# A change to a kernel

A Trainium2 kernel in raw Bass. Each change is traced through the code before it is run; then its result is given, and at the end why.

## The inputs

From the reference program:

~~~python
kernel_name = 'mk_adj_resnorm_d2_adj_r2_60d248'
~~~

The reference program's inputs, by name, type and shape:

~~~text
x: float32 [32, 256, 128]
adj: float32 [32, 256, 256]
L0_gnn_w_se: float32 [3, 128]
L0_gnn_b_se: float32 [3]
L0_gnn_conv1_w: float32 [128, 128, 1]
L0_gnn_bn1_g: float32 [128]
L0_gnn_bn1_b: float32 [128]
L0_gnn_bn1_m: float32 [128]
L0_gnn_bn1_v: float32 [128]
L0_gnn_conv2_w: float32 [128, 128, 17]
L0_gnn_bn2_g: float32 [128]
L0_gnn_bn2_b: float32 [128]
L0_gnn_bn2_m: float32 [128]
L0_gnn_bn2_v: float32 [128]
L0_gnn_w_msg: float32 [128, 128]
L0_gnn_b_msg: float32 [128]
L0_gnn_w_ih: float32 [384, 256]
L0_gnn_b_ih: float32 [384]
L0_gnn_w_hh: float32 [384, 128]
L0_gnn_b_hh: float32 [384]
L1_gnn_eps: float32 [1]
L1_gnn_W1: float32 [128, 256]
L1_gnn_b1: float32 [256]
L1_gnn_W2: float32 [256, 128]
L1_gnn_b2: float32 [128]
~~~

## The kernel

This version passes the check below. Parts that the changes do not touch are left out, as marked.

~~~python
import concourse.bass as bass
from concourse import mybir
from contextlib import ExitStack
import numpy as np
B, N, D = 32, 256, 128
TAPS = 17
HID = 256
NSE = 3
EPS = 1e-5
GB = 4
GROUPS = B // GB
P = 128
PAR = N // P
T = N // PAR
PAIRS = GB // 2
COLS = GB * N
PC = COLS // PAIRS
BLK = PC // P
PAD = (TAPS // 2) // PAR
TL = T + 2 * PAD
NM, NP_, NR = (TAPS + 1) // 2, (TAPS + 1) // 2, TAPS // 2
# ... lines 22 to 30 left out
NFACT = NSE + 2
QW = 32
MSGW = P + 4
MSG_BANKS = ((0, 3), (3, 6), (6, 8))
def laid_out(a):
# ... lines 36 to 40 left out
    vec = np.stack(bn + list(f["L0_gnn_b_ih"].reshape(3, P)) + list(f["L0_gnn_b_hh"].reshape(3, P))
                   + list(f["L1_gnn_b1"].reshape(2, P)) + [np.repeat(f["L1_gnn_eps"], P)], axis=1)
    o["first"] = np.concatenate([vec, f["L0_gnn_conv1_w"][:, :, 0].T], axis=1)
    o["conv2"] = f["L0_gnn_conv2_w"].transpose(1, 2, 0)
# ... lines 45 to 54 stand in the diff
    fp32 = mybir.dt.float32
# ... lines 56 to 59 left out
    adj_v = t["adj"].rearrange("g m b r q n -> g m (b r q n)")
    out_v = out.rearrange("(g h b) (t r) d -> g h t b (r d)", h=PAIRS, b=GB // PAIRS, r=PAR)
    ctx = ExitStack()
    with ctx:
        def sb(name, shape, dt=fp32):
            return ctx.enter_context(nc.sbuf_tensor(name, shape, dt))
        def sem(name):
            return ctx.enter_context(nc.semaphore(name))
        ident_w = sb("ident_w", [P, P])
        ident = ident_w[:, :]
# ... lines 70 to 84 stand in the diff
        bn = sb("bn", [P, 6])
        gbias = sb("gbias", [P, 4])
        minus_half = sb("minus_half", [P, BLK])
# ... lines 88 to 92 left out
        xv = [sb(f"xv{i}", [P, COLS]) for i in range(2)]
        xh = [sb(f"xh{i}", [P, COLS], f32r) for i in range(2)]
        xl = [sb(f"xl{i}", [P, COLS], f32r) for i in range(2)]
        fact = sb("fact", [P, PAR * GB, 2, NFACT])
# ... lines 97 to 108 stand in the diff
        dv = sb("dv", [P, 2, GB, TL])
        sth = sb("sth", [P, 3, GB, TL], f32r)
        stl = sb("stl", [P, 3, GB, TL], f32r)
        usum = sb("usum", [P, GB, PAR, T])
        pre = usum
        xch = sb("xch", [P, GB, PAR, T], f32r)
        xcl = sb("xcl", [P, GB, PAR, T], f32r)
        gbuf = sb("gbuf", [P, 3, PAIRS, PC])
        tr, tz, ghn = (gbuf[:, i, :, :] for i in range(3))
        gwork = sb("gwork", [P, 2, PAIRS, PC])
        nn, xw = gwork[:, 0, :, :], gwork[:, 1, :, :]
# ... lines 120 to 126 stand in the diff
        hid = tail[:, 0:HID // P * COLS].rearrange("p (h f n) -> p h f n", h=PAIRS, f=HID // P)
        ot = tail[:, HID // P * COLS:].rearrange("p (h k d) -> p h k d", h=PAIRS, k=BLK)
# ... lines 129 to 131 left out
        fb = [ctx.enter_context(nc.psum_tensor(f"front{i}", [P, PC], fp32)) for i in range(2)]
        bb = [ctx.enter_context(nc.psum_tensor(f"back{i}", [P, PC], fp32)) for i in range(3)]
        cb = [ctx.enter_context(nc.psum_tensor(f"conv{i}", [P, PC], fp32)) for i in range(3)]
        count = {}
        def stage(name, per_group):
            count[name] = (sem(name), per_group)
            return name
        X_LOADED = stage("x_loaded", 16)
        ADJ_LOADED = stage("adj_loaded", 16)
        STORED = [stage(f"out{h}_stored", 16) for h in range(PAIRS)]
# ... lines 142 to 151 left out
        PRE_READY = stage("pre_ready", 2)
# ... lines 153 to 159 stand in the diff
        FHI_READY = stage("factors_high_ready", 1)
        FLO_READY = stage("factors_low_ready", 1)
# ... lines 162 to 177 stand in the diff
        R_FULL = stage("gate_r_full", 2)
# ... lines 179 to 192 left out
        STATS = [stage(f"stats{k}_ready", 2) for k in (1, 2)]
# ... lines 194 to 202 stand in the diff
        W1_FULL = stage("w1_full", 4)
        HID_READY = stage("hid_ready", 4)
        W2_FULL = stage("w2_full", 2)
        V_READY = stage("v_ready", 2)
        OT_READY = stage("out_ready", 2)
        consts_loaded = sem("consts_loaded")
        first_loaded = sem("first_loaded")
        x_pair0_loaded = sem("x_pair0_loaded")
# ... lines 211 to 216 stand in the diff
        bn_var_ready = sem("bn_var_ready")
        bn_rsqrt_ready = sem("bn_rsqrt_ready")
        bn_ready = sem("bn_ready")
        prep_chain = sem("prep_chain")
        tap_sums = sem("tap_sums")
        w_high = sem("w_high")
        w_low = sem("w_low")
        def wait(eng, name, g, j):
            s, per = count[name]
            v = g * per + j
            if not (isinstance(v, int) and v <= 0):
                eng.wait_ge(s, v)
        def done(ins, name):
            s, per = count[name]
            ins.then_inc(s, 16 if per == 16 else 1)
        def blocks(ap):
            return ap.rearrange("p (k c) -> p k c", c=P)
        def msg_bank(k):
# ... lines 235 to 241 stand in the diff
            return ap.bitcast(fp32)
        def cols(h):
            return slice(h * PC, (h + 1) * PC)
        WHOLE = "whole"
        LAST_ITEMS = ((0, WHOLE), (1, 0), (1, 1))
        def halved(c):
            return c in (0, 1)
        def item(h, c):
            return h + (c if halved(c) else 0)
        def part(c):
            return slice(c * N, (c + 1) * N) if halved(c) else slice(0, PC)
        def part_cols(h, c):
            return slice(h * PC + part(c).start, h * PC + part(c).stop)
        def part_blocks(c):
            return range(c * BLK // 2, (c + 1) * BLK // 2) if halved(c) else range(BLK)
# ... lines 257 to 264 left out
        def bank(kind, h, c, k=0):
            if c is None:
                n = {"gate": 4 * h + k, "y": Y_TILE + h, "agg": AGG_TILE + h, "hid": HID_TILE + 2 * h + k,
                     "out": OUT_TILE + h}[kind]
                return bb[n % 3][:, part(c)]
            return LAST_BANKS[LAST_TILES.index((kind, item(h, c), k)) % 8][:, part(c)]
# ... lines 271 to 279 left out
        block = ctx.enter_context(nc.Block())
        @block.sync
# ... lines 282 to 289 stand in the diff
                dst = out_v[g, h, :, c:c + 1, :] if halved(c) else out_v[g, h, :, :, :]
                done(sp.dma_start(dst, ot[:, h, q, :].rearrange("p (b r) d -> p b (r d)", r=PAR)), STORED[h])
            def prologue():
                sp.dma_start(first_w[:, :], t["first"]).then_inc(first_loaded, 16)
                sp.dma_start(xv[0][:, cols(0)], x_v[0, :, cols(0)]).then_inc(x_pair0_loaded, 16)
# ... lines 295 to 316 stand in the diff
                wait(sp, STORED[0], g, 16)
                wait(sp, STORED[1], g, 32)
            run(sp, prologue, steady, last)
        @block.gpsimd
        def _(pool):
# ... lines 322 to 328 left out
            def rsqrt(k, g, h, c=None):
                q = slice(part_blocks(c).start, part_blocks(c).stop)
                wait(pool, VE[k], g, item(h, c) + 1)
                done(pool.tensor_tensor(rstd[:, k, h, q], rstd[:, k, h, q], minus_half[:, q], ALU.pow), RSTD[k])
            def residual(g, u, h, c=None):
# ... lines 334 to 359 stand in the diff
                pool.memset(three[:, :], 3.0)
                pool.memset(h1[:, :, :, :], 0.0).then_inc(pads_zeroed, 1)
                pool.memset(dv[:, :, :, :], 0.0).then_inc(pads_zeroed, 1)
                pool.memset(full(facthl[:, :, :, :]), 0.0).then_inc(factors_set, 1)
                pool.memset(fact[:, :, :, :], 1.0).then_inc(factors_set, 1)
                pool.wait_ge(exponent_set, 1)
                pool.wait_ge(bn_var_ready, 1)
                pool.tensor_tensor(rs[:, :], rs[:, :], minus_half[:, 0:2], ALU.pow).then_inc(bn_rsqrt_ready, 1)
# ... lines 368 to 398 stand in the diff
                rsqrt(0, g, 0, WHOLE)
# ... lines 400 to 407 stand in the diff
        @block.scalar
        def _(act):
            def high(dst, src, name):
                done(act.activation(dst, src, ACT.Copy), name)
# ... lines 412 to 415 left out
            def h1_out(g, h):
# ... lines 417 to 420 left out
                done(act.activation(h1[:, 2 * h:2 * h + 2, :, PAD:PAD + T].rearrange("p b r t -> p (b r) t"),
                                    blocks(cb[h][:, :]), ACT.Relu, bias=bn[:, 2:3], scale=bn[:, 0:1]), H1_READY)
            def factors_out(g):
                wait(act, FT_FULL, g, 1)
                done(act.activation(factT[:, :, :].rearrange("p s n -> p (s n)"), fb[0][:, :], ACT.Copy), FT_READY)
            def exps(g, b):
# ... lines 427 to 445 stand in the diff
            def gates(g, h, c=None):
                wait(act, HN_FULL, g, item(h, c) + 1)
                done(act.activation(ghn[:, h, part(c)], bank("gate", h, c, 1), ACT.Identity,
                                    bias=gbias[:, 2:3], scale=0.5), GHN_READY)
                wait(act, R_FULL, g, item(h, c) + 1)
                done(act.activation(tr[:, h, part(c)], bank("gate", h, c, 0), ACT.Tanh,
                                    bias=gbias[:, 0:1], scale=0.5), TR_READY)
                wait(act, Z_FULL, g, item(h, c) + 1)
                done(act.activation(tz[:, h, part(c)], bank("gate", h, c, 2), ACT.Tanh,
                                    bias=gbias[:, 1:2], scale=0.5), TZ_READY)
                wait(act, TZ_READY, g, item(h, c) + 1)
                done(act.activation(xw[:, h, part(c)], tz[:, h, part(c)], ACT.Identity, bias=three[:, 0:1]), XW_READY)
                act.activation(tz[:, h, part(c)], tz[:, h, part(c)], ACT.Identity, bias=one[:, 0:1], scale=-1.0)
                wait(act, T2_READY, g, item(h, c) + 1)
# ... lines 460 to 463 left out
            def h_high(g, h, c=None):
                wait(act, AGG_FULL, g, item(h, c) + 1)
                high(hh[:, h, part(c)], bank("agg", h, c), HH_READY)
            def hidden(g, h, c=None):
                for f in range(2):
                    wait(act, W1_FULL, g, 2 * item(h, c) + f + 1)
                    done(act.activation(hid[:, h, f, part(c)], bank("hid", h, c, f), ACT.Relu,
                                        bias=vec[:, B1 + f:B1 + f + 1]), HID_READY)
            def prologue():
# ... lines 473 to 485 left out
                for k in (3, 6):
                    act.wait_ge(tap_sums, k // 3 + 1)
# ... lines 488 to 503 stand in the diff
                xconv_high(0, 0)
                nmp_high(0, 0)
# ... lines 506 to 525 stand in the diff
                h_high(gb, 1)
# ... lines 527 to 537 stand in the diff
                nmp_high(gm, 0)
# ... lines 539 to 557 stand in the diff
                    hidden(g, h, c)
            run(act, prologue, steady, last)
        @block.vector
        def _(dve):
            def low(dst, src, hi, name):
                done(dve.tensor_tensor(dst, src, full(hi), ALU.subtract), name)
# ... lines 564 to 566 left out
            def split(g, st):
                src = (h1[:, :, 1, :], dv[:, 0, :, :], dv[:, 1, :, :])[st]
                if st == 0:
                    wait(dve, H1_READY, g, 2)
                else:
                    wait(dve, DV_READY, g, st)
                wait(dve, CONV_FULL[st], g - 1, 1)
# ... lines 574 to 589 stand in the diff
            def factors(g):
                wait(dve, S_READY, g, 3)
                s = fact[:, :, 0, 1:1 + NSE]
                done(dve.scalar_tensor_tensor(halfsq[:, :, :], s, -0.5, s, ALU.mult, ALU.mult), SSQ_READY)
# ... lines 594 to 600 left out
                done(dve.tensor_copy(sides(0, 0), fact[:, :, :, :]), FHI_READY)
                wait(dve, FHI_READY, g, 1)
# ... lines 603 to 615 stand in the diff
            def shared_sum(g, u, par):
                wait(dve, CONV_FULL[0], g, 1)
                xs = xv[u][:, :].rearrange("p (b r t) -> p b r t", b=GB, r=PAR)
                m = cb[0][:, :].rearrange("p (b t) -> p b t", t=T)
# ... lines 620 to 631 left out
            def gates(g, u, h, c=None):
                wait(dve, GHN_READY, g, item(h, c) + 1)
                wait(dve, TR_READY, g, item(h, c) + 1)
                done(dve.scalar_tensor_tensor(ghn[:, h, part(c)], tr[:, h, part(c)], 1.0, ghn[:, h, part(c)],
                                              ALU.add, ALU.mult), T1_READY)
                wait(dve, IN_FULL, g, item(h, c) + 1)
                wait(dve, T1_READY, g, item(h, c) + 1)
                done(dve.tensor_tensor(ghn[:, h, part(c)], bank("gate", h, c, 3), ghn[:, h, part(c)], ALU.add), T2_READY)
            def gates_end(g, h, c=None):
                wait(dve, N_READY, g, item(h, c) + 1)
                done(dve.tensor_tensor(tr[:, h, part(c)], tz[:, h, part(c)], nn[:, h, part(c)], ALU.mult), F_READY)
                wait(dve, XWX_READY, g, item(h, c) + 1)
                wait(dve, F_READY, g, item(h, c) + 1)
                done(dve.tensor_tensor(tr[:, h, part(c)], tr[:, h, part(c)], xw[:, h, part(c)], ALU.add), Y2_READY)
            def norm_stats(k, g, h, c, src):
                q0, q1 = part_blocks(c).start, part_blocks(c).stop
# ... lines 648 to 651 left out
                wait(dve, STATS[k], g, item(h, c) + 1)
                done(dve.tensor_scalar(rstd[:, k, h, q0:q1], stats[:, k, h, q0:q1, 2], 1.0 / D, (4 * EPS, EPS)[k],
                                       ALU.mult, ALU.add), VE[k])
            def norm_apply(k, g, h, c, src, dst, ready):
                wait(dve, RSTD[k], g, item(h, c) + 1)
# ... lines 657 to 660 left out
            def y_block(h, c):
                tile, q0 = bank("y", h, c), part_blocks(c).start
                return lambda a, b: tile[:, (a - q0) * P:(b - q0) * P]
            def out_block(h):
                return lambda a, b: ot[:, h, a:b, :].rearrange("p q d -> p (q d)")
            def y_stats(g, h, c=None):
                wait(dve, Y_FULL, g, item(h, c) + 1)
# ... lines 668 to 684 stand in the diff
                norm_apply(1, g, h, c, out_block(h), lambda q: ot[:, h, q, :], OT_READY)
            def prologue():
                n = [0]
                def link(ins):
                    n[0] += 1
                    ins.then_inc(prep_chain, 1)
                    dve.wait_ge(prep_chain, n[0])
                def w_low_part(dst, src, hi, k):
                    dve.wait_ge(w_high, k)
                    dve.tensor_tensor(dst, src, full(hi), ALU.subtract).then_inc(w_low, 1)
                dve.wait_ge(first_loaded, 16)
                dve.tensor_scalar(rs[:, 0:1], vec[:, BN1_V:BN1_V + 1], EPS, None, ALU.add)
                dve.tensor_scalar(rs[:, 1:2], vec[:, BN2_V:BN2_V + 1], EPS, None, ALU.add).then_inc(bn_var_ready, 1)
                w_low_part(wl[:, 0, :], c1raw, wh[:, 0, :], 1)
                dve.wait_ge(bn_rsqrt_ready, 1)
                for k in range(2):
# ... lines 701 to 703 left out
                    ins = dve.tensor_tensor(bn[:, c + 2:c + 3], vec[:, 4 * k + 1:4 * k + 2], bn[:, c + 1:c + 2], ALU.subtract)
                ins.then_inc(bn_ready, 1)
# ... lines 706 to 708 left out
                link(dve.tensor_tensor(gbias[:, 0:3], vec[:, BIH:BIH + 3], vec[:, BHH:BHH + 3], ALU.add))
                link(dve.tensor_scalar(gbias[:, 0:2], gbias[:, 0:2], 0.5, None, ALU.mult))
                dve.tensor_scalar(gbias[:, 2:3], vec[:, BHH + 2:BHH + 3], 0.5, None, ALU.mult)
# ... lines 712 to 717 stand in the diff
                    ins = dve.tensor_tensor(msum[:, k:k + n, :], c2raw[:, 2 * k:2 * (k + n):2, :],
                                            c2raw[:, 2 * k + 1:2 * (k + n):2, :], ALU.add)
                    if n < 3:
                        ins = dve.tensor_copy(msum[:, NM - 1, :], c2raw[:, TAPS - 1, :])
                    ins.then_inc(tap_sums, 1)
                w_low_part(wl[:, S_M:S_M + 3, :], msum[:, 0:3, :], wh[:, S_M:S_M + 3, :], 2)
                split(0, 0)
# ... lines 725 to 748 stand in the diff
                w_low_part(w1l[:, :], w1raw, w1h[:, :], 8)
                nmp_low(0, 0)
                nmp_low(0, 1)
                split(1, 0)
                xconv_low(0, 0)
                pre_sum(0, 1)
                split(1, 1)
                xconv_low(0, 1)
# ... lines 757 to 766 stand in the diff
                gates(gb, 1 - u, 1)
                y_stats(gb, 0)
# ... lines 769 to 801 stand in the diff
                    xconv_low(gm, 1)
                    nmp_low(gm, 1)
                    out_apply(gb, 1)
            def last(g, u):
# ... lines 806 to 808 left out
                y_stats(g, 0, WHOLE)
                gates_end(g, 1, 0)
                gates(g, u, 1, 1)
                y_apply(g, 0, WHOLE)
# ... lines 813 to 823 stand in the diff
                out_stats(g, 1, 0)
                out_stats(g, 1, 1)
                for h, c in LAST_ITEMS:
                    out_apply(g, h, c)
            run(dve, prologue, steady, last)
        @block.tensor
        def _(pe):
            def products(bank, terms, first=True, last=True):
                todo = [(a, b) for (ah, al, bh, bl) in terms for (a, b) in ((ah, bh), (ah, bl), (al, bh))]
                for k, (a, b) in enumerate(todo):
                    ins = pe.matmul(bank, a, b, start=first and k == 0, stop=last and k == len(todo) - 1)
                return ins
# ... lines 836 to 838 left out
            def taps(g, st, k0, k1):
                n = (NM, NP_, NR)[st]
                if k0 == 0:
                    wait(pe, ST_READY[st], g, 1)
                    if st == 2:
                        wait(pe, S_READY, g, 3)
                    else:
                        wait(pe, H1_READY, g, st + 1)
                bank = cb[st][:, :].rearrange("p (b t) -> p b t", t=T)
                for k in range(k0, k1):
                    ins = products(bank, [weights("MAB"[st], k) + (sth[:, st, :, k:k + T], stl[:, st, :, k:k + T])],
                                   first=k == 0, last=k == n - 1)
                if k1 == n:
                    done(ins, CONV_FULL[st])
            def conv1(g, u, h):
                wait(pe, U_READY, g - 1, 2) if h == 0 else wait(pe, XSUM_READY, g - 1, 1)
                wait(pe, XL_READY, g, h + 1)
# ... lines 856 to 873 stand in the diff
                        o = (s * PAR + r) * P
                        ins = pe.transpose(fb[0][:, o:o + P], full(a), ident)
                done(ins, FT_FULL)
            def distances(g, b):
# ... lines 878 to 881 left out
                k = slice(b * QW, (b + 1) * QW)
                for rm in range(PAR):
                    ins = pe.matmul(fb[b % 2][:, rm * N:(rm + 1) * N], factT[k, 0, rm * P:(rm + 1) * P],
                                    factT[k, 1, :], start=True, stop=True)
# ... lines 886 to 899 stand in the diff
# ... lines 900 to 902 left out
                r, hn, z, inn = (bank("gate", h, c, k) for k in range(4))
# ... lines 904 to 910 left out
                if i == 0:
                    wait(pe, V_READY, g - 1, 2)
# ... lines 913 to 926 left out
            def y_transpose(g, h, c=None):
# ... lines 928 to 933 left out
# ... lines 934 to 950 stand in the diff
                    if c is None:
                        wait(pe, ((XN_READY, HL_READY), (HL_READY, HID_READY))[h][f], g, 2 - f)
                    else:
                        wait(pe, ((GHN_READY, TZ_READY), (T2_READY, XN_READY), (HL_READY, HL_READY))[i][f], g,
                             ((3, 3), (3, 2), (1, 2))[i][f])
                    wait(pe, HL_READY, g, i + 1)
                    done(products(bank("hid", h, c, f),
                                  [(w1h[:, f * P:(f + 1) * P], w1l[:, f * P:(f + 1) * P],
                                    hh[:, h, part(c)], hl[:, h, part(c)])]), W1_FULL)
            def mlp2(g, h, c=None):
                i = item(h, c)
# ... lines 962 to 971 stand in the diff
# ... lines 972 to 975 left out
                taps(0, M, 0, 3)
# ... lines 977 to 982 stand in the diff
                pe.wait_ge(w_low, 5)
                taps(0, A, 0, 2)
# ... lines 985 to 998 left out
                taps(0, B_, 4, 5)
                conv1(1, 1, 1)
                nmp(0, 1)
                taps(0, B_, 5, NR)
# ... lines 1003 to 1010 stand in the diff
                y_transpose(gb, 0)
                taps(gm, M, 7, NM)
                taps(gm, A, 0, 3)
                y_transpose(gb, 1)
# ... lines 1015 to 1024 stand in the diff
                taps(gm, B_, 1, 2)
                mlp1(gb, 1)
                mlp2(gb, 0)
                taps(gm, B_, 2, 3)
# ... lines 1029 to 1040 left out
            def last(g, u):
                gates(g, u, 0, WHOLE)
                gates(g, u, 1, 0)
                y_transpose(g, 0, WHOLE)
                gates(g, u, 1, 1)
# ... lines 1046 to 1052 stand in the diff
                mlp1(g, 1, 1)
# ... lines 1054 to 1074 left out
~~~

## The check

Each version is built for the chip and then run in the instruction-level simulator with its race detector on. The run must end, and the outputs must be finite and agree with the reference within bounds. A version can fail by a data race, a semaphore race, a deadlock, NaN or inf, wrong values, a read of memory that it has not written, or a refusal by the build. The simulator fills memory that was never written with NaN and refuses most reads of bytes that still belong to an earlier tile.

## Change 1, to the kernel above

~~~diff
--- before.py
+++ after.py
@@ -45,10 +45,11 @@
     ih = f["L0_gnn_w_ih"].reshape(3, P, 2, P).transpose(3, 2, 0, 1)
     hh = f["L0_gnn_w_hh"].reshape(3, P, P).transpose(2, 0, 1)
     o["gates"] = np.concatenate([hh, ih[:, 1], ih[:, 0]], axis=1)
-    o["later"] = np.concatenate([f["L0_gnn_w_msg"].T, f["L0_gnn_w_se"].T, np.zeros((P, 1), np.float32),
-                                 np.tile(f["L0_gnn_b_se"], (P, 1)), np.zeros((P, 1), np.float32), f["L1_gnn_W1"],
-                                 f["L1_gnn_W2"].reshape(2, P, D).transpose(1, 0, 2).reshape(P, 2 * D),
-                                 np.tile(f["L0_gnn_b_msg"], (P, 1)), np.tile(f["L1_gnn_b2"], (P, 1))], axis=1)
+    o["later"] = np.concatenate([f["L0_gnn_w_msg"].T, f["L0_gnn_w_se"].T, np.zeros((P, 1), np.float32), f["L1_gnn_W1"],
+                                 f["L1_gnn_W2"].reshape(2, P, D).transpose(1, 0, 2).reshape(P, 2 * D)], axis=1)
+    brow = np.concatenate([f["L0_gnn_b_msg"], f["L0_gnn_b_se"], np.zeros((1,), np.float32)])
+    row = np.concatenate([np.tile(brow, 3), np.tile(f["L1_gnn_b2"], BLK)])
+    o["rows"] = np.concatenate([np.array([[0.0], [-1.0]], np.float32), np.tile(row, (2, 1))], axis=1)
     o["consts"] = np.eye(P, dtype=np.float32)
     return {n: np.ascontiguousarray(v) for n, v in o.items()}
 def gnn_kernel(nc, t, out):
@@ -70,15 +71,15 @@
         first_w = sb("first_w", [P, NVEC + P])
         vec = first_w[:, 0:NVEC]
         c1raw = first_w[:, NVEC:NVEC + P]
-        W1_AT = MSGW + 4
+        W1_AT = MSGW
         W2_AT = W1_AT + HID
-        later_w = sb("later_w", [P, W2_AT + 2 * D + 2 * P])
+        later_w = sb("later_w", [P, W2_AT + 2 * D])
         wmsg_se = later_w[:, 0:MSGW]
-        bse = later_w[:, MSGW:MSGW + NSE]
         w1raw = later_w[:, W1_AT:W1_AT + HID]
         w2 = later_w[:, W2_AT:W2_AT + 2 * D].rearrange("p (f d) -> p f d", d=D)
-        bmsg = later_w[:, W2_AT + 2 * D:W2_AT + 2 * D + P]
-        b2bc = later_w[:, W2_AT + 2 * D + P:W2_AT + 2 * D + 2 * P]
+        rows = sb("rows", [2, 1 + 3 * MSGW + PC])
+        brow = sb("brow", [2, 3 * MSGW + PC], f32r)
+        ones = sb("ones", [2, P], f32r)
         rs = sb("rs", [P, 2])
         one = sb("one", [P, 1])
         three = sb("three", [P, 1])
@@ -97,12 +98,9 @@
         halfsq = sb("halfsq", [P, PAR * GB, NSE])
         facthl = sb("facthl", [P, 2, PAR * GB, QW], f32r)
         factT = sb("factT", [P, 2, N], f32r)
-        msgh = sb("msgh", [P, PAIRS, BLK, D], f32r)
-        msgl = sb("msgl", [P, PAIRS, BLK, D], f32r)
-        adjT = sb("adjT", [P, GB, PAR, N])
+        msg = sb("msg", [P, PAR, GB, D])
+        adjT = [sb(f"adjT{i}", [P, GB, PAR, N]) for i in range(2)]
         amat = sb("amat", [P, GB, PAR, N])
-        mh = sb("mh", [P, GB, PAR, N], f32r)
-        ml = sb("ml", [P, GB, PAR, N], f32r)
         nmph = sb("nmph", [P, COLS], f32r)
         nmpl = sb("nmpl", [P, COLS], f32r)
         h1 = sb("h1", [P, GB, PAR, TL])
@@ -120,7 +118,6 @@
         stats = sb("stats", [P, 2, PAIRS, BLK, 3])
         rstd = sb("rstd", [P, 2, PAIRS, BLK])
         xn = sb("xn", [P, PAIRS, BLK, D])
-        msg = xn
         hh = sb("hh", [P, PAIRS, PC], f32r)
         hl = sb("hl", [P, PAIRS, PC], f32r)
         tail = sb("tail", [P, (HID // P + 1) * COLS])
@@ -153,7 +150,6 @@
         XCH_READY = stage("xconv_high_ready", 2)
         XCL_READY = stage("xconv_low_ready", 2)
         MSG_FULL = stage("msg_full", 3)
-        MSUM_READY = stage("msg_sum_ready", 3)
         S_READY = stage("se_ready", 3)
         SSQ_READY = stage("se_square_ready", 1)
         U_SE_READY = stage("se_norm_ready", 1)
@@ -162,16 +158,11 @@
         FACT_READY = stage("factors_ready", 1)
         FT_FULL = stage("factors_transposed_full", 1)
         FT_READY = stage("factors_transposed_ready", 1)
-        MSGH_READY = stage("msg_high_ready", 2)
-        MSG_READY = stage("msg_ready", 2)
+        MSG_READY = stage("msg_ready", 3)
         DIST_FULL = stage("dist_full", 4)
         E_READY = stage("exp_ready", 4)
         A_READY = stage("a_ready", 4)
-        AH_READY = stage("a_high_ready", 4)
-        AL_READY = stage("a_low_ready", 4)
         ADJE_READY = stage("adjT_eps_ready", 4)
-        ADJH_READY = stage("adj_high_ready", 4)
-        ADJL_READY = stage("adj_low_ready", 4)
         NMP_FULL = stage("nmp_full", 2)
         NH_READY = stage("nmp_high_ready", 2)
         NL_READY = stage("nmp_low_ready", 2)
@@ -194,9 +185,6 @@
         VE = [stage(f"var_eps{k}_ready", 2) for k in (1, 2)]
         RSTD = [stage(f"rstd{k}_ready", 2) for k in (1, 2)]
         XN_READY = stage("xn_ready", 2)
-        XNH_READY = stage("xn_high_ready", 2)
-        XNL_READY = stage("xn_low_ready", 2)
-        XNB_READY = stage("xnb_ready", 2)
         AGG_FULL = stage("agg_full", 2)
         HH_READY = stage("h_high_ready", 2)
         HL_READY = stage("h_low_ready", 2)
@@ -211,6 +199,9 @@
         conv2_loaded = sem("conv2_loaded")
         gates_loaded = sem("gates_loaded")
         later_loaded = sem("later_loaded")
+        rows_loaded = sem("rows_loaded")
+        rows_high = sem("rows_high")
+        rows_ready = sem("rows_ready")
         exponent_set = sem("exponent_set")
         pads_zeroed = sem("pads_zeroed")
         factors_set = sem("factors_set")
@@ -235,7 +226,7 @@
             q0, q1 = MSG_BANKS[k]
             b = fb[k] if k < 2 else cb[2]
             return b[:, 0:(q1 - q0) * MSGW].rearrange("p (q c) -> p q c", c=MSGW)
-        msg_blocks = msg[:, :, :, :].rearrange("p h k d -> p (h k) d")
+        msg_blocks = msg[:, :, :, :].rearrange("p r b d -> p (r b) d")
         def flat(ap):
             return ap.rearrange("p b r n -> p (b r n)")
         def full(ap):
@@ -282,8 +273,8 @@
         def _(sp):
             def load_x(g, u):
                 done(sp.dma_start(xv[u][:, :], x_v[g, :, :]), X_LOADED)
-            def load_adj(g):
-                done(sp.dma_start(flat(adjT[:, :, :, :]), adj_v[g, :, :]), ADJ_LOADED)
+            def load_adj(g, u):
+                done(sp.dma_start(flat(adjT[u][:, :, :, :]), adj_v[g, :, :]), ADJ_LOADED)
             def store(g, h, c=None):
                 wait(sp, OT_READY, g, item(h, c) + 1)
                 q = slice(part_blocks(c).start, part_blocks(c).stop)
@@ -295,22 +286,22 @@
                 done(sp.dma_start(xv[0][:, cols(1)], x_v[0, :, cols(1)]), X_LOADED)
                 sp.dma_start(c2raw, t["conv2"]).then_inc(conv2_loaded, 16)
                 sp.dma_start(later_w[:, :], t["later"]).then_inc(later_loaded, 16)
-                load_adj(0)
+                sp.dma_start(rows[:, :], t["rows"]).then_inc(rows_loaded, 16)
+                load_adj(0, 0)
                 sp.dma_start(graw, t["gates"]).then_inc(gates_loaded, 16)
                 wait(sp, X_LOADED, 0, 16)
                 load_x(1, 1)
-                wait(sp, ADJL_READY, 0, 4)
-                load_adj(1)
+                wait(sp, ADJ_LOADED, 0, 16)
+                load_adj(1, 1)
             def steady(s, u, front):
                 gb = s - 1
                 if front:
                     wait(sp, XWX_READY, gb, 2)
                     load_x(s + 1, 1 - u)
+                    wait(sp, AGG_FULL, gb, 2)
+                    load_adj(s + 1, 1 - u)
                 store(gb, 0)
                 store(gb, 1)
-                if front:
-                    wait(sp, ADJL_READY, s, 4)
-                    load_adj(s + 1)
             def last(g, u):
                 for h, c in LAST_ITEMS:
                     store(g, h, c)
@@ -334,26 +325,16 @@
                 wait(pool, XW_READY, g, item(h, c) + 1)
                 done(pool.tensor_tensor(xw[:, h, part(c)], xw[:, h, part(c)], xv[u][:, part_cols(h, c)], ALU.mult),
                      XWX_READY)
-            def add_b2(g, h, c=None):
-                q = slice(part_blocks(c).start, part_blocks(c).stop)
-                wait(pool, XN_READY, g, item(h, c) + 1)
-                wait(pool, STORED[h], g - 1, 16)
-                done(pool.tensor_tensor(ot[:, h, q, :], xn[:, h, q, :],
-                                        b2bc.unsqueeze(1).to_broadcast([P, len(part_blocks(c)), D]), ALU.add), XNB_READY)
-            def mask(g, b):
+            def mask(g, u, b):
                 wait(pool, E_READY, g, b + 1)
                 wait(pool, ADJ_LOADED, g, 16)
-                done(pool.tensor_tensor(amat[:, b, :, :], amat[:, b, :, :], adjT[:, b, :, :], ALU.mult),
+                done(pool.tensor_tensor(amat[:, b, :, :], amat[:, b, :, :], adjT[u][:, b, :, :], ALU.mult),
                      A_READY)
-            def add_diagonal(g, b):
-                a = adjT[:, b, :, :].rearrange("p r n -> p (r n)")
+            def add_diagonal(g, u, b):
+                a = adjT[u][:, b, :, :].rearrange("p r n -> p (r n)")
                 dg = bass.AP(a.tensor, a.offset, [a.ap[0], [N + P, PAR], [1, P]])
                 wait(pool, A_READY, g, b + 1)
                 done(pool.tensor_tensor(dg, dg, diag[:, :].unsqueeze(1).to_broadcast([P, PAR, P]), ALU.add), ADJE_READY)
-            def adj_low(g, b):
-                wait(pool, ADJH_READY, g, b + 1)
-                done(pool.tensor_tensor(ml[:, b, :, :], adjT[:, b, :, :], full(mh[:, b, :, :]), ALU.subtract),
-                     ADJL_READY)
             def prologue():
                 pool.memset(minus_half[:, :], -0.5).then_inc(exponent_set, 1)
                 pool.memset(one[:, :], 1.0)
@@ -368,31 +349,25 @@
                 pool.wait_ge(pads_zeroed, 2)
                 differences(0)
                 for b in range(GB):
-                    mask(0, b)
+                    mask(0, 0, b)
                 pool.wait_ge(bn_ready, 3)
                 for b in range(GB):
-                    add_diagonal(0, b)
+                    add_diagonal(0, 0, b)
                 differences(1)
-                for b in range(GB):
-                    adj_low(0, b)
             def steady(s, u, front):
                 gb, gm = s - 1, s
                 residual(gb, 1 - u, 0)
                 residual(gb, 1 - u, 1)
                 rsqrt(0, gb, 0)
                 rsqrt(0, gb, 1)
-                add_b2(gb, 0)
-                add_b2(gb, 1)
                 for b in range(GB):
-                    mask(gm, b)
+                    mask(gm, u, b)
                 rsqrt(1, gb, 0)
                 rsqrt(1, gb, 1)
-                for b in range(GB):
-                    add_diagonal(gm, b)
                 if front:
                     differences(s + 1)
                 for b in range(GB):
-                    adj_low(gm, b)
+                    add_diagonal(gm, u, b)
             def last(g, u):
                 residual(g, u, 0, WHOLE)
                 residual(g, u, 1, 0)
@@ -400,8 +375,6 @@
                 residual(g, u, 1, 1)
                 rsqrt(0, g, 1, 0)
                 rsqrt(0, g, 1, 1)
-                for h, c in LAST_ITEMS:
-                    add_b2(g, h, c)
                 for h, c in LAST_ITEMS:
                     rsqrt(1, g, h, c)
             run(pool, prologue, steady, last)
@@ -427,19 +400,11 @@
                 wait(act, DIST_FULL, g, b + 1)
                 done(act.activation(amat[:, b, :, :].rearrange("p r n -> p (r n)"), fb[b % 2][:, :], ACT.Exp,
                                     scale=2.0), E_READY)
-            def msg_high(g, h):
-                wait(act, MSUM_READY, g, h + 2)
-                done(act.activation(msgh[:, h, :, :], msg[:, h, :, :], ACT.Relu), MSGH_READY)
-            def a_high(g, b):
-                wait(act, A_READY, g, b + 1)
-                high(mh[:, b, :, :], amat[:, b, :, :], AH_READY)
-            def adj_high(g, b):
-                wait(act, NMP_FULL, g, b // 2 + 1)
-                wait(act, ADJE_READY, g, b + 1)
-                high(mh[:, b, :, :], adjT[:, b, :, :], ADJH_READY)
-            def xn_high(g, h, c=None):
-                wait(act, XN_READY, g, item(h, c) + 1)
-                high(hh[:, h, part(c)], xn[:, h, :, :].rearrange("p k d -> p (k d)")[:, part(c)], XNH_READY)
+            def msg_out(g, k):
+                q0, q1 = MSG_BANKS[k]
+                wait(act, MSG_FULL, g, k + 1)
+                wait(act, NMP_FULL, g - 1, 2)
+                done(act.activation(msg_blocks[:, q0:q1, :], msg_bank(k)[:, :, 0:D], ACT.Relu), MSG_READY)
             def nmp_high(g, h):
                 wait(act, NMP_FULL, g, h + 1)
                 high(nmph[:, cols(h)], fb[h][:, :], NH_READY)
@@ -488,16 +453,12 @@
                     act.activation(wh[:, S_M + k:S_M + k + 3, :], msum[:, k:k + 3, :], ACT.Copy).then_inc(w_high, 1)
                 act.activation(wh[:, S_A:S_A + NP_, :], c2raw[:, 0:TAPS:2, :], ACT.Copy).then_inc(w_high, 1)
                 act.activation(wh[:, S_B:S_B + NR, :], c2raw[:, 1:TAPS:2, :], ACT.Copy).then_inc(w_high, 1)
-                msg_high(0, 0)
-                msg_high(0, 1)
+                for k in range(3):
+                    msg_out(0, k)
                 factors_out(0)
                 for b in range(GB):
                     exps(0, b)
-                a_high(0, 0)
-                a_high(0, 1)
                 x_high(1, 1)
-                a_high(0, 2)
-                a_high(0, 3)
                 act.wait_ge(gates_loaded, 16)
                 act.activation(wh[:, S_GATE:S_GATE + 9, :], graw, ACT.Copy).then_inc(w_high, 1)
                 act.activation(w1h[:, :], w1raw, ACT.Copy).then_inc(w_high, 1)
@@ -506,20 +467,16 @@
                 h1_out(1, 0)
                 h1_out(1, 1)
                 nmp_high(0, 1)
-                for b in range(GB):
-                    adj_high(0, b)
                 xconv_high(0, 1)
             def steady(s, u, front):
                 gb, gm, gf = s - 1, s, s + 1
-                msg_high(gm, 0)
-                msg_high(gm, 1)
+                for k in range(3):
+                    msg_out(gm, k)
                 gates(gb, 0)
                 factors_out(gm)
                 gates(gb, 1)
                 if front:
                     x_high(gf, 1 - u)
-                xn_high(gb, 0)
-                xn_high(gb, 1)
                 exps(gm, 0)
                 exps(gm, 1)
                 h_high(gb, 0)
@@ -527,11 +484,7 @@
                 exps(gm, 2)
                 exps(gm, 3)
                 hidden(gb, 0)
-                a_high(gm, 0)
-                a_high(gm, 1)
                 hidden(gb, 1)
-                a_high(gm, 2)
-                a_high(gm, 3)
                 xconv_high(gm, 0)
                 if front:
                     h1_out(gf, 0)
@@ -539,19 +492,13 @@
                 if front:
                     h1_out(gf, 1)
                     nmp_high(gm, 1)
-                    for b in range(GB):
-                        adj_high(gm, b)
                     xconv_high(gm, 1)
                 else:
                     xconv_high(gm, 1)
                     nmp_high(gm, 1)
-                    for b in range(GB):
-                        adj_high(gm, b)
             def last(g, u):
                 for h, c in LAST_ITEMS:
                     gates(g, h, c)
-                for h, c in LAST_ITEMS:
-                    xn_high(g, h, c)
                 for h, c in LAST_ITEMS:
                     h_high(g, h, c)
                 for h, c in LAST_ITEMS:
@@ -574,16 +521,11 @@
                 done(dve.tensor_copy(sth[:, st, :, :], src), STH_READY)
                 wait(dve, STH_READY, g, st + 1)
                 low(stl[:, st, :, :], src, sth[:, st, :, :], ST_READY[st])
-            def messages(g, k):
+            def embed_out(g, k):
                 q0, q1 = MSG_BANKS[k]
-                m = msg_bank(k)
                 wait(dve, MSG_FULL, g, k + 1)
-                wait(dve, NMP_FULL, g - 1, 2)
-                done(dve.tensor_tensor(msg_blocks[:, q0:q1, :], m[:, :, 0:D],
-                                       bmsg.unsqueeze(1).to_broadcast([P, q1 - q0, D]), ALU.add), MSUM_READY)
-                done(dve.tensor_tensor(fact[:, q0:q1, :, 1:1 + NSE],
-                                       m[:, :, D:D + NSE].unsqueeze(2).to_broadcast([P, q1 - q0, 2, NSE]),
-                                       bse.unsqueeze(1).unsqueeze(1).to_broadcast([P, q1 - q0, 2, NSE]), ALU.add), S_READY)
+                done(dve.tensor_copy(fact[:, q0:q1, :, 1:1 + NSE],
+                                     msg_bank(k)[:, :, D:D + NSE].unsqueeze(2).to_broadcast([P, q1 - q0, 2, NSE])), S_READY)
             def sides(at, step):
                 a = facthl[:, 0, :, at:at + NFACT]
                 return bass.AP(a.tensor, a.offset, [a.ap[0], a.ap[1], [PAR * GB * QW + step, 2], [1, NFACT]])
@@ -603,13 +545,6 @@
                 done(dve.tensor_tensor(sides(NFACT, NFACT), fact[:, :, :, :], full(sides(0, 0)), ALU.subtract),
                      FLO_READY)
                 done(dve.tensor_copy(sides(2 * NFACT, -NFACT), full(sides(0, 0))), FACT_READY)
-            def msg_low(g, h):
-                wait(dve, MSGH_READY, g, h + 1)
-                done(dve.scalar_tensor_tensor(msgl[:, h, :, :], msg[:, h, :, :], 0.0, full(msgh[:, h, :, :]),
-                                              ALU.max, ALU.subtract), MSG_READY)
-            def a_low(g, b):
-                wait(dve, AH_READY, g, b + 1)
-                low(ml[:, b, :, :], amat[:, b, :, :], mh[:, b, :, :], AL_READY)
             def nmp_low(g, h):
                 wait(dve, NH_READY, g, h + 1)
                 low(nmpl[:, cols(h)], fb[h][:, :], nmph[:, cols(h)], NL_READY)
@@ -668,17 +603,15 @@
                 norm_stats(0, g, h, c, y_block(h, c))
             def y_apply(g, h, c=None):
                 norm_apply(0, g, h, c, y_block(h, c), lambda q: xn[:, h, q, :], XN_READY)
-            def xn_low(g, h, c=None):
-                wait(dve, XNH_READY, g, item(h, c) + 1)
-                low(hl[:, h, part(c)], xn[:, h, :, :].rearrange("p k d -> p (k d)")[:, part(c)], hh[:, h, part(c)], XNL_READY)
             def h_low(g, h, c=None):
                 wait(dve, HH_READY, g, item(h, c) + 1)
                 low(hl[:, h, part(c)], bank("agg", h, c), hh[:, h, part(c)], HL_READY)
             def out_stats(g, h, c=None):
                 wait(dve, W2_FULL, g, item(h, c) + 1)
-                wait(dve, XNB_READY, g, item(h, c) + 1)
+                wait(dve, STORED[h], g - 1, 16)
                 row = ot[:, h, :, :].rearrange("p k d -> p (k d)")[:, part(c)]
-                done(dve.tensor_tensor(row, bank("out", h, c), row, ALU.add), V_READY)
+                xrow = xn[:, h, :, :].rearrange("p k d -> p (k d)")[:, part(c)]
+                done(dve.tensor_tensor(row, bank("out", h, c), xrow, ALU.add), V_READY)
                 wait(dve, V_READY, g, item(h, c) + 1)
                 norm_stats(1, g, h, c, out_block(h))
             def out_apply(g, h, c=None):
@@ -712,6 +645,12 @@
                 dve.tensor_copy(gbias[:, 3:4], vec[:, BIH + 2:BIH + 3]).then_inc(bn_ready, 1)
                 dve.scalar_tensor_tensor(diag[:, :], ident, vec[:, EPS1:EPS1 + 1], ident,
                                          ALU.mult, ALU.add).then_inc(bn_ready, 1)
+                dve.tensor_copy(ones[:, :], one[0:2, 0:1].to_broadcast([2, P]))
+                dve.wait_ge(rows_loaded, 16)
+                dve.tensor_copy(brow[:, :], rows[:, 1:]).then_inc(rows_high, 1)
+                dve.wait_ge(rows_high, 1)
+                dve.scalar_tensor_tensor(brow[:, :], full(brow[:, :]), rows[:, 0:1], rows[:, 1:],
+                                         ALU.mult, ALU.add).then_inc(rows_ready, 1)
                 dve.wait_ge(conv2_loaded, 16)
                 for k in range(0, NM, 3):
                     n = min(3, NM - 1 - k)
@@ -725,24 +664,17 @@
                 w_low_part(wl[:, S_M + 3:S_M + 6, :], msum[:, 3:6, :], wh[:, S_M + 3:S_M + 6, :], 3)
                 w_low_part(wl[:, S_M + 6:S_M + NM, :], msum[:, 6:NM, :], wh[:, S_M + 6:S_M + NM, :], 4)
                 w_low_part(wl[:, S_A:S_A + NP_, :], c2raw[:, 0:TAPS:2, :], wh[:, S_A:S_A + NP_, :], 5)
-                dve.wait_ge(later_loaded, 16)
                 dve.wait_ge(factors_set, 2)
                 for k in range(3):
-                    messages(0, k)
+                    embed_out(0, k)
                 factors(0)
                 split(0, 1)
-                msg_low(0, 0)
-                msg_low(0, 1)
                 split(0, 2)
                 w_low_part(wl[:, S_B:S_B + NR, :], c2raw[:, 1:TAPS:2, :], wh[:, S_B:S_B + NR, :], 6)
                 shared_sum(0, 0, 0)
                 shared_sum(0, 0, 1)
-                a_low(0, 0)
-                a_low(0, 1)
                 x_low(1, 1, 0)
                 x_low(1, 1, 1)
-                a_low(0, 2)
-                a_low(0, 3)
                 pre_sum(0, 0)
                 dve.wait_ge(gates_loaded, 16)
                 w_low_part(wl[:, S_GATE:S_GATE + 9, :], graw, wh[:, S_GATE:S_GATE + 9, :], 7)
@@ -757,10 +689,8 @@
             def steady(s, u, front):
                 gb, gm, gf = s - 1, s, s + 1
                 for k in range(3):
-                    messages(gm, k)
+                    embed_out(gm, k)
                 factors(gm)
-                msg_low(gm, 0)
-                msg_low(gm, 1)
                 split(gm, 2)
                 gates(gb, 1 - u, 0)
                 gates_end(gb, 0)
@@ -769,33 +699,27 @@
                 gates_end(gb, 1)
                 y_apply(gb, 0)
                 y_stats(gb, 1)
-                xn_low(gb, 0)
                 y_apply(gb, 1)
                 shared_sum(gm, u, 0)
-                xn_low(gb, 1)
                 shared_sum(gm, u, 1)
                 h_low(gb, 0)
                 h_low(gb, 1)
                 if front:
                     x_low(gf, 1 - u, 0)
                     x_low(gf, 1 - u, 1)
-                a_low(gm, 0)
-                a_low(gm, 1)
                 pre_sum(gm, 0)
                 out_stats(gb, 0)
-                a_low(gm, 2)
-                a_low(gm, 3)
                 xconv_low(gm, 0)
                 out_stats(gb, 1)
                 nmp_low(gm, 0)
                 if front:
+                    split(gf, 0)
                     out_apply(gb, 0)
                     nmp_low(gm, 1)
-                    split(gf, 0)
-                    out_apply(gb, 1)
                     pre_sum(gm, 1)
                     split(gf, 1)
                     xconv_low(gm, 1)
+                    out_apply(gb, 1)
                 else:
                     pre_sum(gm, 1)
                     out_apply(gb, 0)
@@ -813,11 +737,8 @@
                 gates_end(g, 1, 1)
                 y_stats(g, 1, 0)
                 y_stats(g, 1, 1)
-                xn_low(g, 0, WHOLE)
                 y_apply(g, 1, 0)
                 y_apply(g, 1, 1)
-                xn_low(g, 1, 0)
-                xn_low(g, 1, 1)
                 for h, c in LAST_ITEMS:
                     h_low(g, h, c)
                 out_stats(g, 0, WHOLE)
@@ -856,18 +777,23 @@
                 done(products(cb[h][:, :], [weights("conv1", 0) + (xh[u][:, cols(h)], xl[u][:, cols(h)])]), C1_FULL)
             def messages(g, u):
                 wait(pe, XL_READY, g, 2)
+                wait(pe, MSG_READY, g - 1, 3)
+                wait(pe, S_READY, g - 1, 3)
                 for k, (q0, q1) in enumerate(MSG_BANKS):
                     if k < 2:
                         wait(pe, NL_READY, g - 1, k + 1)
                     else:
                         wait(pe, XSUM_READY, g - 1, 2)
                     m = msg_bank(k)
+                    n = (q1 - q0) * MSGW
+                    pe.matmul(m.rearrange("p q c -> p (q c)"), ones[:, :], brow[:, 0:n], start=True, stop=False)
                     for q in range(q0, q1):
                         c = (q % GB * PAR + q // GB) * P
-                        ins = pe.matmul(m[:, q - q0, :], xv[u][:, c:c + P], wmsg_se, start=True, stop=True)
+                        ins = pe.matmul(m[:, q - q0, :], xv[u][:, c:c + P], wmsg_se, start=False, stop=q == q1 - 1)
                     done(ins, MSG_FULL)
             def factors(g):
                 wait(pe, FACT_READY, g, 1)
+                wait(pe, MSG_READY, g, 3)
                 for s in range(2):
                     for r in range(PAR):
                         a = facthl[:, s, r * GB:(r + 1) * GB, :].rearrange("p b c -> p (b c)")
@@ -886,14 +812,16 @@
                 done(ins, DIST_FULL)
             def gather(tile, c, lhs, rhs):
                 for k, b in enumerate((c,) if halved(c) else range(2)):
-                    ins = products(tile[:, k * N:(k + 1) * N], [lhs(b, rm) + rhs(b, rm) for rm in range(PAR)])
+                    for rm in range(PAR):
+                        ins = pe.matmul(tile[:, k * N:(k + 1) * N], lhs(b, rm), rhs(b, rm), start=rm == 0,
+                                        stop=rm == PAR - 1)
                 return ins
             def nmp(g, h):
                 wait(pe, E_READY, g, h + 3)
-                wait(pe, MSG_READY, g, 2)
-                wait(pe, AL_READY, g, 2 * h + 2)
-                done(gather(fb[h], None, lambda b, rm: (msgh[:, rm, 2 * h + b, :], msgl[:, rm, 2 * h + b, :]),
-                            lambda b, rm: (mh[:, 2 * h + b, rm, :], ml[:, 2 * h + b, rm, :])), NMP_FULL)
+                wait(pe, MSG_READY, g, 3)
+                wait(pe, A_READY, g, 2 * h + 2)
+                done(gather(fb[h], None, lambda b, rm: msg[:, rm, 2 * h + b, :],
+                            lambda b, rm: amat[:, 2 * h + b, rm, :]), NMP_FULL)
             def gates(g, u, h, c=None):
                 n = part_cols(h, c)
                 xx = (xh[u][:, n], xl[u][:, n])
@@ -934,17 +862,16 @@
                 for k, q in enumerate(part_blocks(c)):
                     ins = pe.transpose(bank("y", h, c)[:, k * P:(k + 1) * P], tr[:, h, q * P:(q + 1) * P], ident)
                 done(ins, Y_FULL)
-            def aggregate(g, h, c=None):
+            def aggregate(g, u, h, c=None):
                 i = item(h, c)
                 if c is not None:
                     wait(pe, (T2_READY, XN_READY, TR_READY)[i], g, (2, 1, 3)[i])
                 elif h == 0:
                     wait(pe, T2_READY, g, 2)
-                wait(pe, XNL_READY, g, i + 1)
-                wait(pe, ADJL_READY, g, 2 * h + 2)
-                block = lambda b, rm: slice((2 * b + rm) * P, (2 * b + rm + 1) * P)
-                done(gather(bank("agg", h, c), c, lambda b, rm: (hh[:, h, block(b, rm)], hl[:, h, block(b, rm)]),
-                            lambda b, rm: (mh[:, 2 * h + b, rm, :], ml[:, 2 * h + b, rm, :])), AGG_FULL)
+                wait(pe, XN_READY, g, i + 1)
+                wait(pe, ADJE_READY, g, 2 * h + 2)
+                done(gather(bank("agg", h, c), c, lambda b, rm: xn[:, h, PAR * b + rm, :],
+                            lambda b, rm: adjT[u][:, 2 * h + b, rm, :]), AGG_FULL)
             def mlp1(g, h, c=None):
                 i = item(h, c)
                 for f in range(2):
@@ -962,10 +889,13 @@
                 wait(pe, HID_READY, g, 2 * i + 2)
                 if c is not None:
                     wait(pe, (XN_READY, HL_READY, HID_READY)[i], g, (3, 3, 1)[i])
+                n = part(c).stop - part(c).start
+                pe.matmul(bank("out", h, c), ones[:, :], brow[:, 3 * MSGW:3 * MSGW + n], start=True, stop=False)
                 for k, q in enumerate(part_blocks(c)):
                     for f in range(2):
                         ins = pe.matmul(bank("out", h, c)[:, k * P:(k + 1) * P], hid[:, h, f, q * P:(q + 1) * P],
-                                        w2[:, f, :], start=f == 0, stop=f == 1)
+                                        w2[:, f, :], start=False,
+                                        stop=f == 1 and k == len(part_blocks(c)) - 1)
                 done(ins, W2_FULL)
             M, A, B_ = 0, 1, 2
             def prologue():
@@ -977,6 +907,7 @@
                 pe.wait_ge(w_low, 3)
                 taps(0, M, 3, 6)
                 pe.wait_ge(later_loaded, 16)
+                pe.wait_ge(rows_ready, 1)
                 messages(0, 0)
                 pe.wait_ge(w_low, 4)
                 taps(0, M, 6, NM)
@@ -1003,8 +934,8 @@
                 pe.wait_ge(w_low, 8)
             def steady(s, u, front):
                 gb, gm, gf, ub = s - 1, s, s + 1, 1 - u
+                taps(gm, M, 0, 7)
                 messages(gm, u)
-                taps(gm, M, 0, 7)
                 gates(gb, ub, 0)
                 factors(gm)
                 gates(gb, ub, 1)
@@ -1015,10 +946,10 @@
                 taps(gm, A, 3, 8)
                 distances(gm, 0)
                 distances(gm, 1)
-                aggregate(gb, 0)
+                aggregate(gb, ub, 0)
                 taps(gm, A, 8, NP_)
                 taps(gm, B_, 0, 1)
-                aggregate(gb, 1)
+                aggregate(gb, ub, 1)
                 distances(gm, 2)
                 distances(gm, 3)
                 mlp1(gb, 0)
@@ -1046,7 +977,7 @@
                 y_transpose(g, 1, 0)
                 y_transpose(g, 1, 1)
                 for h, c in LAST_ITEMS:
-                    aggregate(g, h, c)
+                    aggregate(g, u, h, c)
                 mlp1(g, 0, WHOLE)
                 mlp1(g, 1, 0)
                 mlp2(g, 0, WHOLE)
~~~

### Trace

**Step 1. The hunks in order.**
- Host layout: `later` loses three bias fields; a two-row `rows` array is added.
- SBUF: `later_w` shrinks, `rows`, `brow`, `ones` appear, `msgh/msgl/mh/ml` go, `msg` becomes its own buffer, `adjT` becomes two buffers.
- Stages: MSUM, MSGH, AH, AL, ADJH, ADJL, XNH, XNL, XNB go; MSG_READY becomes 3 per group; three `rows_*` semaphores are new.
- SP: `load_adj(g, u)`, with new waits and a new place.
- Pool: `add_b2` and `adj_low` go; `add_diagonal` moves after `differences`.
- ACT: `msg_out` replaces `msg_high`; the high splits of a, adj and xn go.
- DVE: `embed_out` replaces `messages`; the bias is built in the prologue; `out_stats` reads `xn`; `split(gf, 0)` moves up.
- PE: bias matmuls, single fp32 gathers, new waits, and `taps(gm, M, 0, 7)` before `messages`.

**Step 2. Shapes and space.** MSGW = 132 and PC = 512. The row is 3·132 + 512 = 908, plus one column: 909, as `rows` has. `later` is 132 + 256 + 256, which matches `W1_AT` and `W2_AT`. SBUF loses 24 KiB of split buffers and about 1 KiB of `later_w`, and gains 4 KiB (`msg`), 8 KiB (`adjT`) and under 8 KiB (rows). The total falls.

**Step 3. Is the bias right?** `brow` first holds the rounded row. The second instruction computes `brow * rows[:,0:1] + rows[:,1:]`. Row 0 has scalar 0 and keeps the rounded value; row 1 has −1 and holds the remainder. Two rows of ones sum both. `rows_high` lies between the dependent DVE instructions. PE waits `rows_ready`. Does `ones` read an unwritten `one`? Pool sets `one` before the rsqrt that increments `bn_rsqrt_ready`, on which DVE has already waited. Core 0 serves both instructions for those partitions, in order.

**Step 4. PSUM accumulation.** The first matmul covers 396, 396 or 264 columns with `start=True`; the block matmuls use `start=False`. The Trainium skill's PSUM page says that a later matmul without the first flag adds where the bit is set, and every column's bit is set by the bias. `mlp2` is the same over 512 or 256 columns. Nothing reopens the group in between.

**Step 5. Message banks.** `msg_out` (ACT) and `embed_out` (DVE) both wait for `MSG_FULL` k+1 and read the same bank at disjoint columns. Nothing orders the two reads. The skill says that even two reads by different engines on one bank and quadrant collide on the chip. Neither read changes bytes, so this is not a conventional data race; whether the simulator's detector reports two reads is not shown. It remains a possible B.

Is reuse ordered? `messages` waits `MSG_READY, g-1, 3` and `S_READY, g-1, 3`. `factors` waits `MSG_READY, g, 3` before it overwrites fb[0]. `taps(B_)` on cb[2] waits S_READY and not MSG_READY, but in steady it follows `factors(gm)` on PE, so ACT's read is over. The prologue's first B taps are left out.

**Step 6. amat, msg, xn.** `exps(s+1)` overwrites `amat` after DIST_FULL, which PE reaches after `nmp(s)`; ACT's `nmp_high` has also waited NMP_FULL. `msg_out` waits `NMP_FULL, g-1, 2`. `xn` is rewritten by DVE after `h_low(g)`, hence after the aggregate that reads it. `out_stats` reads `xn` on the engine that wrote it, and W2_FULL follows XN_READY.

**Step 7. adjT bytes.** At s = 1, u = 1: `wait(sp, AGG_FULL, gb, 2)` waits for value 2, then `load_adj(2, 0)` writes adjT[0]. Group 0's mask and diagonal precede ADJE_READY, for which the aggregate waited, and the aggregates are done. So the bytes are free. The same holds at s = 6, where group 7 goes to adjT[1] after group 5.

**Step 8. ADJ_LOADED counts.** Question: is load s complete, and its waiter served, before load s+1 is issued on the same semaphore? In the prologue, `wait(sp, ADJ_LOADED, 0, 16)` separates loads 0 and 1. In steady the old `wait(sp, ADJL_READY, s, 4)` lay behind mask s, hence behind load s. It is gone. The new wait concerns group gb = s−1.

At s = 1, load 1 is in flight from the prologue; `mask(1, 1, b)` waits for 32. `load_adj(2, 0)` needs XWX_READY 2 and AGG_FULL 2. AGG_FULL(0) comes from `aggregate(0, ...)`, which needs XN_READY(0) and ADJE_READY(0). The latter reaches back to load 0 only. XN_READY(0) comes through `rsqrt(0, gb, ...)`, which Pool issues before `mask(gm, u, b)`. PE passes `distances(1, 0)` and `(1, 1)` first, whose printed part involves no mask. ACT's exps and DVE's work before this point need neither A_READY(1) nor ADJ_LOADED.

**Step 9. Can another path close it?** SP's stores wait OT_READY of older groups. The load of x waits XWX(gb), made by Pool's `residual` before the masks. `mask(1, ., 3)` waits E_READY(1, 4); DIST_FULL for b = 3 comes from `distances(gm, 3)`, which PE issues after `aggregate(gb, ub, 1)`. So Pool's last wait for 32 can run while load 2 is already incrementing. The DMA page states that with two DMAs in flight on one semaphore, the later one's engine completions can fill the earlier count, and that issue on one queue does not order completions. The wait for 32 might therefore be met by a mix of loads 1 and 2. The pattern repeats at s = 2 to 6: the wait for 16(s+1) against load s+1.

**Step 10. Remaining places.** X_LOADED stays ordered: `x_high(gf)` on ACT precedes the later gates that feed XWX. STORED is ordered through `out_stats`. `split(gf, 0)` moved earlier needs H1_READY(gf), and ACT's `h1_out(gf, 1)` comes before `nmp_high(gm, 1)`, so the printed order shows no cycle. DVE's removed `later_loaded` wait is covered through MSG_FULL, since PE waits for it. The final group's aggregates use adjT[u] with XN_READY i+1 and ADJE_READY.

**Step 11. Weighing.** Values, shapes, space and byte order hold as printed. Two places lack an order: the paired ACT and DVE reads of a message bank, and the overlapping ADJ_LOADED loads. The second could be a semaphore race by structure at s = 1 to 6, though in real time load s has probably long landed. The forecast is a semaphore race on ADJ_LOADED, with a pass likely only if the detector judges by actual timing.

Verdict before the run: it fails with a semaphore race (chance of passing: 32 in 100).

### Result

The version failed with a data race.

~~~text
PsumBankConflict: PSUM bank conflict (core 0): Activation READ(front0) and the earlier DVE READ(front0) both use PSUM bank 0, partitions 0-31, and nothing orders them: the earlier instruction is DVE instruction #30 and engine Activation is only synchronized with DVE instructions through #27.
Prior Instruction I-1074 : DVE TensorCopy wait:S[msg_full]>=1 out=[dt.float32@fact_set+1:[[80, 128], [5, 6], [1, 3]]] in=[dt.float32@front0_set+128:[[512, 128], [132, 3], [0, 2], [1, 3]]]  update:S[se_ready]++1
Current Instruction I-498 : ACT Activation wait:S[msg_full]>=1 out=[dt.float32@msg_set:[[1024, 128], [1, 384]]] in=[dt.float32@front0_set:[[512, 128], [132, 3], [1, 128]], 0, 1, 0] func=ActivationFunctionType.Relu  update:S[msg_ready]++1
~~~

## Trying a fix

Step 5 found this fault: `msg_out` (Activation I-498) and `embed_out` (DVE #30, I-1074) share PSUM bank 0, with ACT synchronized only through #27. One reader must wait for the other, and `taps` for the later. Steps 8 and 9 suspect a second missing order, on `ADJ_LOADED`.

~~~diff
--- before.py
+++ after.py
@@ -300,4 +300,5 @@
                     load_x(s + 1, 1 - u)
                     wait(sp, AGG_FULL, gb, 2)
+                    wait(sp, ADJ_LOADED, s, 16)
                     load_adj(s + 1, 1 - u)
                 store(gb, 0)
@@ -404,4 +405,5 @@
                 q0, q1 = MSG_BANKS[k]
                 wait(act, MSG_FULL, g, k + 1)
+                wait(act, S_READY, g, k + 1)
                 wait(act, NMP_FULL, g - 1, 2)
                 done(act.activation(msg_blocks[:, q0:q1, :], msg_bank(k)[:, :, 0:D], ACT.Relu), MSG_READY)
@@ -763,5 +765,5 @@
                     wait(pe, ST_READY[st], g, 1)
                     if st == 2:
-                        wait(pe, S_READY, g, 3)
+                        wait(pe, MSG_READY, g, 3)
                     else:
                         wait(pe, H1_READY, g, st + 1)
~~~

ACT reads each message bank only after DVE's S_READY increment, and the B taps wait for ACT's MSG_READY, which follows S_READY. Load s+1 is issued only after load s has landed, so its increments follow those that the mask counts. In the printed order `embed_out` needs nothing from its group's `msg_out`, so no cycle appears. The remaining risk is another lost order that the first conflict hid, likely in left-out lines. Chance of passing: 73 in 100.

The patched version passed the check.

The run confirms the added orders together; no hunk was tested alone, and the patched version was not run on a chip. The patch cures the missing order on the message banks. It gives up ACT's overlap with DVE on a message bank, and load s+1 issued while load s is in flight. In steady the `taps` hunk adds nothing: `factors(gm)` already waits `MSG_READY, g, 3` on PE. In the prologue its need rests on left-out lines.

## Why change 1 failed

The deciding rule is on the Trainium skill's PSUM page: two engines on one bank and quadrant must be ordered, reads against reads included. The common wait on PE's `MSG_FULL` orders each reader after the writer, not one reader after the other.

Before the change the messages in the bank were read only on DVE: both instructions of the old `messages` stood there, in one queue, and ACT read `msg` in SBUF. On a chip such a pair could return wrong data and end with error 1004 when the reads overlap in time.

The trace in hindsight. Step 5 found the exact pair, then weakened it: "not a conventional data race; whether the simulator's detector reports two reads is not shown." Yet the page cited in that step counts two reads as a collision, and the two identical `MSG_FULL` waits were both printed.

Step 11 then ranked the `ADJ_LOADED` race first, although the bank conflict lies in group 0's messages and the suspected race would begin only at s = 1. The earlier place should have led.

The race that steps 8 and 9 suspected on `ADJ_LOADED` was not reported by the first run. An increment that a wait did not count is safe when it is ordered after the wait, or after the increments that the wait counted. The patched version supplies the second order with `wait(sp, ADJ_LOADED, s, 16)`, as the prologue already did for load 1. What the overlapping loads alone would have reported was not run.

To carry over. When a change moves one of two accesses to a PSUM bank and quadrant to another engine, reads included, check that one is ordered after the other's completion, directly or through other waits. Disjoint columns and a shared wait on the producer do not order two engines on the same bank and quadrant.
